# A change to a kernel

A Trainium2 kernel in raw Bass. Each change is traced through the code before it is run; then its result is given, and at the end why.

## The inputs

The reference program's inputs, by name, type and shape:

~~~text
x: float32 [6250, 256]
src: int32 [106250]
dst: int32 [106250]
L0_gnn_W_l: float32 [256, 256]
L0_gnn_W_r: float32 [256, 256]
L0_gnn_att: float32 [4, 64]
L0_gnn_bias: float32 [256]
L0_gnn_W1: float32 [256, 256]
L0_gnn_b1: float32 [256]
L0_gnn_W2: float32 [256, 256]
L0_gnn_b2: float32 [256]
L0_gnn_gamma1: float32 [256]
L0_gnn_beta1: float32 [256]
L0_gnn_gamma2: float32 [256]
L0_gnn_beta2: float32 [256]
L0_ffn_Wg: float32 [256, 8]
L0_ffn_bg: float32 [8]
L0_ffn_W1: float32 [8, 256, 512]
L0_ffn_b1: float32 [8, 512]
L0_ffn_W2: float32 [8, 512, 256]
L0_ffn_b2: float32 [8, 256]
~~~

## The kernel

This version passes the check below. Parts that the changes do not touch are left out, as marked.

~~~python
# ... lines 1 to 3 stand in the diff
from concourse import mybir
F32 = mybir.dt.float32
BF16 = mybir.dt.bfloat16
F32R = mybir.dt.float32r
I32 = mybir.dt.int32
U32 = mybir.dt.uint32
ALU = mybir.AluOpType
ACT = mybir.ActivationFunctionType
AX = mybir.AxisListType
P = 128
N = 6250
D = 256
DH = D // P
H = 4
C = D // H
# ... lines 19 to 21 left out
NEG = 2.0 ** 100
EDGES = 106250
NT = (N + P - 1) // P
# ... lines 25 to 29 left out
T = 32
NU = T // 2
NCH = (UNITS + NU - 1) // NU
# ... lines 33 to 36 left out
FULLQ = EDGES // (P * P)
# ... lines 38 to 45 left out
XC = C + 2
XW = H * XC
XRW = XW + H
PARTS = 2
E = 8
HID = 512
# ... lines 52 to 58 stand in the diff
BATCH = 2 * P
BATCHES = (N + BATCH - 1) // BATCH
REGION = (BATCHES + 1) * BATCH
SLOT_STEPS = (K * N + E * (BATCH - 1)) // BATCH
ZW = D + 1
def link_on(dve, k):
    def link(ins):
        k.linked += 1
        ins.then_inc(k.chain, 1)
        dve.wait_ge(k.chain, k.linked)
# ... lines 69 to 73 left out
def give_root(nc, k, act, root, var):
    k.given += 1
    act.wait_ge(k.var_ready, k.given)
    nc.scalar.activation(root, var, ACT.Sqrt).then_inc(k.root_ready, 1)
# ... lines 78 to 88 left out
def wait_past(engine, semaphore, value):
    if isinstance(value, int) and value <= 0:
        return
    engine.wait_ge(semaphore, value)
def gate_views(row):
    f, b = H * (T + 1), H * T
    cut = lambda at, n: row[:, at:at + n].rearrange("p (h t) -> p h t", h=H)
    return cut(0, f), cut(f, f), cut(2 * f, b), cut(2 * f + b, b)
class Program:
    pass
def heads_of(row):
    return row.rearrange("p (h w) -> p h w", w=XC)
def prepare_edges(nc, k):
    with ExitStack() as ctx:
        sb = lambda name, shape, dt=F32: ctx.enter_context(nc.sbuf_tensor(name, shape, dt))
        sem = lambda name: ctx.enter_context(nc.semaphore(name))
# ... lines 105 to 137 left out
        first = sb("p_first", [NCH, T + 2])
# ... lines 139 to 153 left out
        with nc.Block() as block:
            @block.sync
            def _(sp):
# ... lines 157 to 160 left out
                for a, name in enumerate((k.dst, k.src)):
                    at = FULLQ * P * P
                    if ROWS_LAST:
                        sp.dma_start(rows_i[0:ROWS_LAST, a, FULLQ, :],
                                     name[at:at + ROWS_LAST * P].rearrange("(p e) -> p e", e=P)).then_inc(loaded, 16)
                        at += ROWS_LAST * P
                    if EDGES_LAST:
                        sp.dma_start(rows_i[ROWS_LAST:ROWS_LAST + 1, a, FULLQ, 0:EDGES_LAST],
                                     name[at:EDGES].rearrange("(p e) -> p e", p=1)).then_inc(loaded, 16)
# ... lines 170 to 196 left out
            def _(act):
# ... lines 198 to 217 left out
            def _(pool):
# ... lines 219 to 233 left out
            def _(dve):
# ... lines 235 to 254 left out
                nc.vector.tensor_tensor(below[:, :, :], edge[:, None, :].to_broadcast([P, Q, NT - 1]),
                                        last_f[:, :, None].to_broadcast([P, Q, NT - 1]), ALU.is_gt).then_inc(patterned, 1)
# ... lines 257 to 288 left out
                for n in (1, 2, 4, 8):
                    at = min(n, NU - 1 - n)
# ... lines 291 to 298 left out
                nc.vector.tensor_tensor(rel[:, :, :], slot_f[:, 0], blk_at[:, :, None].to_broadcast([P, SG, P]),
                                        ALU.subtract).then_inc(rel_ready, 1)
# ... lines 301 to 309 left out
                nc.vector.tensor_scalar(cut_bf[:, :, 1:P], cut_bf[:, :, 1:P], -NEG, None, ALU.mult).then_inc(rel_ready, 1)
# ... lines 311 to 320 left out
                for g in range(2):
                    n = min(4, SG - 4 * g)
                    at = slice(4 * g * P, (4 * g + n) * P)
                    dve.wait_ge(turned, 2 + g)
                    nc.vector.tensor_scalar(k.neg_rel[:, at], rel_ps[:, g, 0:n * P], -1.0, None, ALU.mult)
                for g in range(2):
                    n = min(4, SG - 4 * g)
                    at = slice(4 * g * P, (4 * g + n) * P)
# ... lines 329 to 354 left out
            def _(pe):
# ... lines 356 to 397 left out
def project_nodes(nc, k):
    RING = 4
    ROWS = 8
    AHEAD = RING - 1
    TURN = LN_HALF - AHEAD
    with ExitStack() as ctx:
        sb = lambda name, shape, dt=F32: ctx.enter_context(nc.sbuf_tensor(name, shape, dt))
        pb = lambda name, shape: ctx.enter_context(nc.psum_tensor(name, shape, F32))
        sem = lambda name: ctx.enter_context(nc.semaphore(name))
        x_all, w_ext, mean, rstd, tmp = k.x_all, k.w_ext, k.ln_mean, k.ln_rstd, k.ln_tmp
# ... lines 408 to 411 left out
        parts = sb("xr_parts", [P, ROWS, PARTS, XRW])
# ... lines 413 to 417 left out
        z_ready, zt_done, zt_taken = sem("n_z"), sem("n_zt"), sem("n_zt_taken")
# ... lines 419 to 422 left out
        with nc.Block() as block:
            @block.sync
            def _(sp):
                def store(t, s):
# ... lines 427 to 429 left out
                    sp.dma_start(k.xr_rows[bass.ds(row, P), :], parts[:, s].rearrange("p a w -> p (a w)")).then_inc(stored[s], 16)
# ... lines 431 to 440 left out
            def _(pool):
# ... lines 442 to 447 left out
            def _(dve):
                link = link_on(dve, k)
                def normalise(t, s):
                    s %= RING
                    wait_past(dve, zt_done, t - (RING - 1))
                    if not isinstance(t, int) or t >= RING:
                        dve.wait_ge(z_kept[s], (t - s) * (16 // RING))
                    nc.vector.tensor_scalar(z_sb[:, s, :], x_all[:, bass.ds(t, 1), :], mean[:, bass.ds(t, 1)],
                                            rstd[:, bass.ds(t, 1)], ALU.subtract, ALU.mult).then_inc(z_ready, 1)
                def self_logits(t, s, between=lambda: None):
# ... lines 458 to 463 left out
                    nc.vector.tensor_reduce(xr_sb[:, s, XW:XRW], heads_of(g_sb[:, b, :]), AX.X, ALU.add).then_inc(xr_full, 1)
                    if not isinstance(t, int) or t >= 1:
                        low_part(t - 1, (s - 1) % ROWS)
                def low_part(t, s):
                    dve.wait_ge(high_ready, t + 1)
                    nc.vector.tensor_tensor(parts[:, s, 1, :].bitcast(F32R), xr_sb[:, s, :], parts[:, s, 0, :], ALU.subtract).then_inc(low_ready, 1)
# ... lines 470 to 487 left out
            def _(act):
                def take_zt(t, s):
# ... lines 490 to 492 left out
                    nc.scalar.copy(zt_sb[:, s % 2], zt_ps[:, s % 2, 0:D].rearrange("p (h n) -> p h n", h=2)).then_inc(zt_taken, 1)
# ... lines 494 to 502 left out
                def high_part(t, s):
                    act.wait_ge(xr_full, t + 1)
                    nc.scalar.copy(parts[:, s, 0, :].bitcast(F32R), xr_sb[:, s, :]).then_inc(high_ready, 1)
                take_zt(0, 0)
                def both(t, s):
                    take_zt(t + 1, (s + 1) % ROWS)
                    take_x(t, s)
# ... lines 510 to 517 left out
            def _(pe):
                def turn(t, s):
                    pe.wait_ge(z_ready, t + 1)
# ... lines 521 to 534 left out
                def both(t, s):
                    turn(t + 1, (s + 1) % RING)
                    project(t, s % 2)
                tiles(pe, NTP - 1, RING, RING, both)
                project(NTP - 1, (NTP - 1) % 2)
def pack_blocks(nc, k, link, rows, bits, bit):
    flat = rows[:, :, :].rearrange("o c h -> o (c h)")
# ... lines 542 to 561 left out
def attend(nc, k):
    QT = 4
    QUADS = T // QT
    RING = 2 * NU
    LEAD = 5
# ... lines 567 to 574 left out
    with ExitStack() as ctx:
        sb = lambda name, shape, dt=F32: ctx.enter_context(nc.sbuf_tensor(name, shape, dt))
        pb = lambda name, shape: ctx.enter_context(nc.psum_tensor(name, shape, F32))
        sem = lambda name: ctx.enter_context(nc.semaphore(name))
# ... lines 579 to 656 left out
        with nc.Block() as block:
            @block.gpsimd
            def _(pool):
# ... lines 660 to 672 left out
                def step(c, p):
                    for h in range(NU):
                        more = h + LEAD >= NU
                        if has_logits(c + more):
                            gather(c + more, (p + more) % 2, (h + LEAD) % NU)
# ... lines 678 to 682 left out
            def _(sp):
                def loads(c, p):
# ... lines 685 to 687 left out
                    for j in range(QUADS):
# ... lines 689 to 693 left out
                        if j % 2 == 0:
                            wait_past(sp, far_n_ready, c * QUADS + (j - 2))
                            at = (c * T + j * QT) * P
                            sp.dma_start(rel_bc[:, j // 2 % 2].rearrange("p q t e -> p (q t e)"),
                                         k.rel_rows[bass.ds(at, 2 * QT * P)].partition_broadcast(P)).then_inc(rel_in[j // 2 % 2], 16)
# ... lines 699 to 710 left out
            def _(act):
                def indices(c, half):
                    nc.scalar.copy(idx[:, half, :], k.src_e[:, bass.ds(c * T, T)]).then_inc(idx_ready, 1)
                def near_nodes(c, j):
# ... lines 715 to 717 left out
                    nc.scalar.activation(far_n[:, :, :], rel_bc[:, j // 2 % 2, j % 2], ACT.Abs, bias=k.neg_col[:, 0:1]).then_inc(far_n_ready, 1)
                def hot_nodes(c, j):
                    act.wait_ge(far_n_ready, c * QUADS + (j + 1))
                    wait_past(act, f_done, c * NU + 2 * (j - 1))
                    nc.scalar.activation(hot_n[:, j % 2], far_n[:, :, :], ACT.Relu, scale=-1.0,
                                         bias=k.one[:, 0:1]).then_inc(hot_n_ready, 1)
                def near_edges(c, j):
# ... lines 725 to 728 left out
                    for u in range(QT):
                        nc.scalar.activation(far_e[:, u, :], k.iota_row[:, :], ACT.Abs,
                                             bias=near_rel[:, j * QT + u:j * QT + u + 1]).then_inc(far_e_ready, 1)
                def hot_edges(c, j):
                    act.wait_ge(far_e_ready, c * (T + 1) + ((j + 1) * QT + 1))
                    wait_past(act, sum_done, c * NU + 2 * (j - 1))
                    nc.scalar.activation(hot_e[:, j % 2], far_e[:, :, :], ACT.Relu, scale=-1.0,
                                         bias=k.one[:, 0:1]).then_inc(hot_e_ready, 1)
# ... lines 737 to 745 left out
                def side_masks(c):
                    for i in range(2):
                        nc.scalar.activation(side[:, i], rel_r[:, bass.ds(c - 1, 1), :].rearrange("p o e -> p (o e)"),
                                             ACT.Abs, scale=-1.0, bias=ends[:, i, bass.ds(c - 1, 1)]).then_inc(sides_ready, 1)
                    act.wait_ge(sides_ready, 3 * c - 1)
                    nc.scalar.activation(side[:, :, :], side[:, :, :], ACT.Copy, scale=-NEG).then_inc(sides_ready, 1)
# ... lines 752 to 762 left out
                def step(c):
                    soft_in = softmax_in(c)
                    if isinstance(c, int):
                        other, ring = (c + 1) % 2, xl_e[:, (c + 1) % 2 * T:(c + 1) % 2 * T + T, :]
                    else:
                        other = ring_half(mybir.EngineType.Activation, c)[1]
                        ring = xl_e.rearrange("p (s t) w -> p s t w", s=2)[:, bass.ds(other, 1)].rearrange("p o t w -> p (o t) w")
                        other = bass.ds(other, 1)
                    for j in range(QUADS):
                        last = j + 1 == QUADS
                        quad = (c + last, (j + 1) % QUADS) if has_logits(c + last) else None
                        edges = behind(c, 2 * j + 3, SUM)
                        if edges:
                            edges = edges[0], edges[2] // 2
                        if quad:
                            near_nodes(*quad)
                            hot_nodes(*quad)
                        if has_logits(c):
                            own_logits(c, 2 * j)
                        if soft_in and j == 0:
                            take_rows(c)
                        if soft_in and j == 3:
                            weights(c, ring)
                        if edges:
                            near_edges(*edges)
                            hot_edges(*edges)
                        if has_logits(c):
                            own_logits(c, 2 * j + 1)
                        if soft_in and j == 0:
                            side_masks(c)
                        if soft_in and j == 2:
                            exponents(c)
                        if soft_in and j == 3:
                            fade_factor(c)
                        if j == 4 and has_logits(c + 1):
                            if not isinstance(c, int) or c > 0:
                                act.wait_ge(f_done, c * NU)
                            target = idx[:, other, :]
                            nc.scalar.copy(target if isinstance(c, int) else target.rearrange("p o t -> p (o t)"),
                                           k.src_e[:, bass.ds((c + 1) * T, T)]).then_inc(idx_ready, 1)
# ... lines 803 to 807 left out
            def _(dve):
# ... lines 809 to 833 left out
                def messages(cc, half, hh):
                    if hh == 0:
                        dve.wait_ge(exs_ready, cc + 1)
                    at = half[:, 2 * hh:2 * hh + 2, :].rearrange("p t (h w) -> p t h w", w=XC)
                    nc.vector.tensor_tensor(at[:, :, :, 0:C], at[:, :, :, 0:C], at[:, :, :, C:C + 1].to_broadcast([P, 2, H, C]),
                                            ALU.mult).then_inc(msg_ready, 1)
                def add_up(cc, hh, block, alone):
# ... lines 841 to 847 left out
                    at = k.acc[:, bass.ds(block, 1), :].rearrange("p o w -> p (o w)")
                    nc.vector.tensor_tensor(at, o_ps[:, hh % 2, 0:XW], at, ALU.add).then_inc(added, 1)
                def softmax(cc, part, block=None):
                    did = cc * SOFT
                    def done(i, ins):
                        ins.then_inc(soft, 1)
# ... lines 854 to 857 left out
                    flat = lambda a: a.rearrange("p h t -> p (h t)")
                    if part == 0:
                        wait_past(dve, faded_turned, cc)
                        node = ends[0:1, 0, bass.ds(cc, 1)]
                        nc.vector.tensor_scalar(spot[:, 0], k.iota_row[0:1, :], node, None, ALU.is_equal).then_inc(spot_ready, 1)
# ... lines 863 to 897 left out
                    if part == 3:
                        dve.wait_ge(peak_done, cc + 1)
                        first = sm_ps[0:1, P:2 * P].rearrange("p (h t) -> p h t", t=T)[:, :, 0]
# ... lines 901 to 904 left out
                    if part == 4:
                        dve.wait_ge(faded_turned, cc + 1)
                        at = k.acc[:, bass.ds(block, 1), :].rearrange("p o (h w) -> p (o h) w", w=XC)
                        done(15, nc.vector.tensor_tensor(at, at, sm_ps[:, 2:2 + H][:, :, None].to_broadcast([P, H, XC]),
                                                         ALU.mult))
                def step(c):
                    word = nc.values_load_multi_w_load_instructions(k.words[:, bass.ds(c, 1)], engines=[mybir.EngineType.DVE],
                                                                    min_val=0, max_val=2 * WORD_HALF - 1)[1][0]
                    blocks = blocks_of(word)
                    if isinstance(c, int):
                        halves = [xl_e[:, (c + b) % 2 * T:(c + b) % 2 * T + T, :] for b in range(2)]
                    else:
                        odd = word // WORD_HALF
                        halves = [xl_e.rearrange("p (s t) w -> p s t w", s=2)[:, bass.ds(s, 1)].rearrange("p o t w -> p (o t) w")
                                  for s in (odd, (odd + 1) & 1)]
                    for h in range(NU):
                        sums = behind(c, h, ADD)
                        if has_logits(c):
                            settle(c, h)
                        if sums:
                            add_up(sums[0], sums[2], blocks[h], not has_logits(c))
                        msgs = behind(c, h, MSG)
                        if msgs:
                            messages(msgs[0], halves[msgs[1] % 2], msgs[2])
                        if has_logits(c):
                            logits_of(c, h, sums)
                        if softmax_in(c) and h in (0, 2, 4, 5):
                            softmax(c - 1, (0, 2, 4, 5).index(h))
                steps_alone(dve, step)
            @block.tensor
            def _(pe):
# ... lines 936 to 993 left out
                def step(c, p):
                    for h in range(NU):
                        if has_logits(c):
                            logits_of(c, p, h)
                        if softmax_in(c) and h in (0, 2, 4):
                            softmax(c - 1, h // 2)
                        sums = behind(c, h, SUM)
                        if sums:
                            sums_of(sums[0], (p + sums[1]) % 2, sums[2])
                        if softmax_in(c) and h in (5, 6, 8):
                            softmax(c - 1, (5, 6, 8).index(h) + 3)
# ... lines 1005 to 1015 left out
def join_heads(nc, k):
    B = 2
    STEPS = (NT + B - 1) // B
    RING = 4
    with ExitStack() as ctx:
        sb = lambda name, shape, dt=F32: ctx.enter_context(nc.sbuf_tensor(name, shape, dt))
        pb = lambda name, shape: ctx.enter_context(nc.psum_tensor(name, shape, F32))
        sem = lambda name: ctx.enter_context(nc.semaphore(name))
        par = sb("j_par", [P, 2, DH])
        bias = sb("j_bias", [P, DH])
# ... lines 1026 to 1030 left out
        mean = sb("j_mean", [P, 2, B, D])
# ... lines 1032 to 1038 left out
        own_scaled, own_ready, scaled, joined, turned, kept, did = (sem("j_own_scaled"), sem("j_own_s"), sem("j_scaled"),
# ... lines 1040 to 1042 left out
        with nc.Block() as block:
            @block.sync
            def _(sp):
                def load(i, s):
                    wait_past(sp, own_ready, i - (RING - 1))
                    at = bass.ds(i * (B * P), B * P)
                    sp.dma_start(xl[:, s], k.xl_rows[at, :].rearrange("(u p) w -> p u w", p=P)).then_inc(xl_in[s], 16)
                    sp.dma_start(z[:, s], k.z_rows[at, :].rearrange("(u p) d -> p u d", p=P)).then_inc(z_in[s], 16)
                for i in range(RING):
                    load(i, i)
                with nc.allow_non_contiguous_dma(reason="one number of each feature"):
                    for i, v in enumerate((k.gamma1, k.beta1)):
                        sp.dma_start(par[:, i], v.rearrange("(h p) -> p h", p=P)).then_inc(par_in, 16)
                    sp.dma_start(bias[:, :], k.bias.rearrange("(h p) -> p h", p=P)).then_inc(par_in, 16)
                tiles(sp, STEPS, 0, RING, load, RING)
            @block.gpsimd
            def _(pool):
# ... lines 1060 to 1072 left out
            def _(dve):
# ... lines 1074 to 1081 left out
                def scale(i, s, n=B):
                    rows = k.acc[:, bass.ds(i * B, n), :].rearrange("p b (h w) -> p b h w", w=XC)[:, :, :, 0:C]
                    wait_past(dve, turned, i - 1)
                    nc.vector.tensor_tensor(heads(mean[:, s % 2, 0:n]), rows,
                                            over[:, bass.ds(i * B, n), :][:, :, :, None].to_broadcast([P, n, H, C]),
                                            ALU.mult).then_inc(scaled, 1)
                def join(i, s, n=B):
                    dve.wait_ge(own_ready, i + 1)
                    dve.wait_ge(scaled, i + 1)
# ... lines 1091 to 1102 left out
                def both(i, s):
                    scale(i, s)
                    measure(i - 2)
                    join(i, s)
# ... lines 1107 to 1114 left out
                dve.wait_ge(did, STEPS * DH)
                root = lambda var: ask_root(nc, k, dve, var)
                batch_scale(nc, link, stats, par, k.norm1, tmp, root)
            @block.scalar
            def _(act):
                act.wait_ge(par_in, 48)
                def keep(i, s):
                    act.wait_ge(turned, i + 1)
                    for h in range(DH):
                        nc.scalar.activation(k.feat[:, h, bass.ds(i * (B * P), B * P)], turn_ps[:, s % 2, h, :], ACT.Identity,
                                             bias=bias[:, h:h + 1]).then_inc(kept, 1)
# ... lines 1126 to 1128 left out
            def _(pe):
# ... lines 1130 to 1138 left out
def feed_forward(nc, k):
    with ExitStack() as ctx:
        sb = lambda name, shape, dt=F32: ctx.enter_context(nc.sbuf_tensor(name, shape, dt))
        pb = lambda name, shape: ctx.enter_context(nc.psum_tensor(name, shape, F32))
        sem = lambda name: ctx.enter_context(nc.semaphore(name))
# ... lines 1144 to 1156 left out
        with nc.Block() as block:
            @block.sync
            def _(sp):
# ... lines 1160 to 1167 left out
                sp.dma_start(k.x1[:, 0:whole, :], k.x[0:whole * P, :].rearrange("(t p) d -> p t d", p=P)).then_inc(k.x1_in, 16)
                sp.dma_start(k.x1[0:N - whole * P, whole, :], k.x[whole * P:N, :]).then_inc(k.x1_in, 16)
            @block.vector
            def _(dve):
                link = link_on(dve, k)
                dve.wait_ge(w_in, after_join + 96)
                def add(c, s):
                    dve.wait_ge(down_done, c + 1)
                    dve.wait_ge(normed, 2 * c + 2)
                    for h in range(DH):
                        at = k.feat[:, h, bass.ds(c * W, W)]
                        nc.vector.scalar_tensor_tensor(at, down_ps[:, s, h, 0:W], b2[:, h:h + 1], at, ALU.add,
# ... lines 1180 to 1186 left out
                root = lambda var: ask_root(nc, k, dve, var)
                batch_scale(nc, link, stats, par, k.norm2, tmp, root)
            @block.scalar
            def _(act):
                act.wait_ge(w_in, after_join + 96)
                def norm(c, s):
                    for h in range(DH):
                        at = k.feat[:, h, bass.ds(c * W, W)]
                        nc.scalar.activation(at, at, ACT.Identity, scale=k.norm1[:, 0, h:h + 1],
                                             bias=k.norm1[:, 1, h:h + 1]).then_inc(normed, 1)
                def act_up(c, s):
                    act.wait_ge(up_done, c + 1)
                    wait_past(act, down_done, c - 1)
                    for h in range(DH):
                        nc.scalar.activation(hid[:, s, h], up_ps[:, s, h, 0:W], ACT.Relu,
                                             bias=b1[:, h:h + 1]).then_inc(hid_ready, 1)
                norm(0, 0)
                norm(1, 1)
                def both(c, s):
                    norm(c + 2, s)
                    act_up(c, s)
                tiles(act, CHUNKS - 2, 3, 2, both)
# ... lines 1209 to 1212 left out
            def _(pe):
# ... lines 1214 to 1230 left out
                up(0, 0)
                def both(c, s):
                    up(c + 1, 1 - s)
                    down(c, s)
                tiles(pe, CHUNKS - 1, 2, 2, both)
# ... lines 1236 to 1242 stand in the diff
    with ExitStack() as ctx:
        sb = lambda name, shape, dt=F32: ctx.enter_context(nc.sbuf_tensor(name, shape, dt))
        pb = lambda name, shape: ctx.enter_context(nc.psum_tensor(name, shape, F32))
        sem = lambda name: ctx.enter_context(nc.semaphore(name))
        pad = k.spare[:, 0:2 * ZW].rearrange("p (u w) -> p u w", u=2)
        z = sb("r_z", [P, NT, ZW])
        at = [2 * ZW]
        def spare(shape):
            n = int(np.prod(shape))
            at[0] += n
            names = "abc"[:len(shape)]
            return k.spare[:, at[0] - n:at[0]].rearrange(f"p ({' '.join(names)}) -> p {' '.join(names)}",
                                                        **dict(zip(names[1:], shape[1:])))
        y = spare((Y_RING, DH, P))
        zt = spare((2, DH, P))
        wg = sb("r_wg", [P, DH, E])
        bg = sb("r_bg", [1, E])
        bg_all = sb("r_bg_all", [1, G, E])
        ones = sb("r_ones", [P, P])
        below = sb("r_below", [P, P])
# ... lines 1263 to 1268 stand in the diff
        which = sb("r_which", [P, G, E])
        chosen = sb("r_chosen", [P, K, G, E])
        either = sb("r_either", [P, G, E])
        rank = sb("r_rank", [P, G, E])
        best = sb("r_best", [P, G])
        total = sb("r_total", [P, E, G])
        before = sb("r_before", [P, E, G])
        ahead = sb("r_ahead", [P, E, G])
        opened = sb("r_opened", [P, E, G])
        count = sb("r_count", [P, E])
        place = sb("r_place", [P, K, G])
# ... lines 1280 to 1282 left out
        region = sb("r_region", [P, E])
# ... lines 1284 to 1289 left out
        slot_f = sb("r_slot_f", [1, 2, SLOT_STEPS])
        y_ps = pb("r_y_ps", [P, Y_RING, 512])
        zt_ps = pb("r_zt_ps", [P, 2, 512])
        score_ps = pb("r_score_ps", [P, 2, 512])
        rank_ps = pb("r_rank_ps", [P, 2, 256])
# ... lines 1295 to 1301 stand in the diff
            @block.sync
            def _(sp):
                sp.dma_start(wg[:, :, :], k.Wg.rearrange("(h p) e -> p h e", p=P)).then_inc(w_in, 16)
                sp.dma_start(bg[:, :], k.bg.rearrange("(o e) -> o e", o=1)).then_inc(w_in, 16)
                for g in range(len(GROUPS)):
                    a, b = FIRST[g], FIRST[g + 1]
                    whole = b if tokens(b - 1) == P else b - 1
                    sp.wait_ge(summed, b)
                    sp.dma_start(k.acc_rows[a * P:whole * P, :].rearrange("(t p) d -> p t d", p=P),
                                 k.x1[:, a:whole, :]).then_inc(kept, 16)
                    if whole < b:
                        sp.dma_start(k.acc_rows[whole * P:N, :], k.x1[0:tokens(whole), whole, :]).then_inc(kept, 16)
# ... lines 1314 to 1323 left out
                for u in range(2):
                    sp.dma_start(k.acc_rows[N + u * P:N + (u + 1) * P, :], pad[:, u, 0:D]).then_inc(pads_stored, 16)
                sp.wait_ge(pads_stored, 32 * (E + 2))
                sp.wait_ge(kept, 16 * (len(GROUPS) + (NTAIL < P)))
            @block.scalar
            def _(act):
                def norm(t):
                    n = tokens(t)
                    wait_past(act, y_turned, t - (Y_RING - 1))
                    for h in range(DH):
                        nc.scalar.activation(y[:, t % Y_RING, h, 0:n], k.feat[:, h, t * P:t * P + n], ACT.Identity,
                                             scale=k.norm2[:, 0, h:h + 1], bias=k.norm2[:, 1, h:h + 1]).then_inc(y_ready, 1)
                def take(t):
                    n = tokens(t)
                    act.wait_ge(z_turned, t + 1)
                    wait_past(act, scored, t - 1)
                    nc.scalar.copy(zt[:, t % 2, :, 0:n],
                                   zt_ps[:, t % 2, 0:DH * P].rearrange("p (h n) -> p h n", h=DH)[:, :, 0:n]).then_inc(z_taken, 1)
# ... lines 1342 to 1357 stand in the diff
                def turn_y(t):
                    n = tokens(t)
                    pe.wait_ge(y_ready, 2 * t + 2)
                    wait_past(pe, summed, t - (Y_RING - 1))
                    for h in range(DH):
                        last = nc.tensor.transpose(y_ps[0:n, t % Y_RING, h * P:(h + 1) * P], y[:, t % Y_RING, h, 0:n], k.ident[:, :])
                    last.then_inc(y_turned, 1)
                def turn_z(t):
                    n = tokens(t)
                    pe.wait_ge(z_ready, t + 1)
# ... lines 1368 to 1371 left out
                def biases(g):
                    n = GROUPS[g]
                    nc.tensor.matmul(score_ps[:, g % 2, 0:n * E], ones[0:1, :], bg_all[:, 0:n, :].rearrange("o t e -> o (t e)"),
                                     start=True, stop=False, skip_group_check=True)
                def score(g, t):
                    n, i = tokens(t), t - FIRST[g]
                    pe.wait_ge(z_taken, t + 1)
                    for h in range(DH):
                        last = nc.tensor.matmul(score_ps[0:n, g % 2, i * E:(i + 1) * E], zt[:, t % 2, h, 0:n], wg[:, h, :],
# ... lines 1381 to 1387 stand in the diff
                    spans = [(0, whole, P)] + [(whole, n, tokens(FIRST[g] + whole))] * (whole < n)
                    for a, b, m in spans:
                        nc.tensor.matmul(rank_ps[:, 0, a * E:b * E], below[0:m, :], flat[0:m, a * E:b * E], start=True, stop=True)
                        last = nc.tensor.matmul(rank_ps[:, 1, a * E:b * E], ones[0:m, :], flat[0:m, a * E:b * E], start=True, stop=True)
                    last.then_inc(ranked, 1)
                for t in tiles_of(0):
                    turn_y(t)
                pe.wait_ge(w_in, before_route + 32)
# ... lines 1396 to 1401 stand in the diff
                        if i < len(tiles_of(g)):
# ... lines 1403 to 1409 stand in the diff
                link(nc.vector.memset(ones[:, :], 1.0))
                nc.vector.tensor_scalar(below[:, :], k.iota_row[:, :], k.iota_col[:, 0:1], None, ALU.is_gt)
                nc.vector.tensor_scalar(expert[:, :], k.iota_row[:, 0:E], float(-E), None, ALU.add)
                nc.vector.tensor_scalar(region[:, :], k.iota_row[:, 0:E], float(REGION), None, ALU.mult)
                nc.vector.tensor_scalar(steps_of[:, :], k.iota_row[0:1, 0:BATCHES], float(BATCH), None, ALU.mult)
                nc.vector.memset(stats[:, NT - 1:NT, :], 0.0)
                nc.vector.memset(total[:, :, :], 0.0)
                nc.vector.memset(opened[:, :, :], 1.0)
                link(nc.vector.memset(count[:, :], 0.0))
                link(nc.vector.memset(opened[:, :, 0:1], 0.0))
                dve.wait_ge(iotas, 1)
                link(nc.vector.tensor_copy(z[:, :, D:ZW], ids_i[:, :, None]))
                dve.wait_ge(w_in, before_route + 32)
                nc.vector.tensor_copy(bg_all[:, :, :], bg[:, None, :].to_broadcast([1, G, E])).then_inc(biased, 1)
                dve.wait_ge(k.x1_in, 32)
                def add(t):
                    n = tokens(t)
                    dve.wait_ge(y_turned, t + 1)
                    nc.vector.tensor_tensor(k.x1[0:n, t, :], y_ps[0:n, t % Y_RING, 0:D], k.x1[0:n, t, :], ALU.add).then_inc(summed, 1)
                def measure_row(t):
# ... lines 1430 to 1440 stand in the diff
                    at, half = slice(FIRST[g], FIRST[g + 1]), D // 2
                    st, var, square = stats[:, at], tmp[:, 0, at], tmp[:, 1, at]
                    dve.wait_ge(measured, FIRST[g + 1])
                    nc.vector.tensor_tensor(square, st[:, :, 2], st[:, :, 5], ALU.add)
                    link(nc.vector.tensor_tensor(var, st[:, :, 1], st[:, :, 4], ALU.subtract))
                    link(nc.vector.tensor_tensor(var, var, var, ALU.mult))
                    link(nc.vector.tensor_scalar(var, var, 0.25, None, ALU.mult))
                    link(nc.vector.scalar_tensor_tensor(var, square, 0.5 / half, var, ALU.mult, ALU.add))
                    k.asked += 1
                    asked[g] = k.asked
                    nc.vector.tensor_scalar(var, var, EPS, None, ALU.add).then_inc(k.var_ready, 1)
                    link(nc.vector.tensor_tensor(mean[:, at], st[:, :, 1], st[:, :, 4], ALU.add))
                    link(nc.vector.tensor_scalar(mean[:, at], mean[:, at], 0.5, None, ALU.mult))
                def inverse(g):
# ... lines 1455 to 1505 stand in the diff
                        nc.vector.tensor_scalar(pad[:, u, D:ZW], k.iota_col[:, 0:1], float(N + u * P), None, ALU.add)
                def close():
                    nc.vector.tensor_copy(pad_at[:, :], region[0:1, :]).then_inc(pads_ready, 1)
                    link(nc.vector.scalar_tensor_tensor(count[:, :], k.iota_row[:, 0:E], float(-REGION), region[:, :], ALU.mult,
                                                        ALU.add))
                    link(nc.vector.tensor_tensor(past[:, 0:BATCHES, :], count[0:1, None, :].to_broadcast([1, BATCHES, E]),
                                                 steps_of[:, :, None].to_broadcast([1, BATCHES, E]), ALU.is_gt))
                    link(nc.vector.tensor_reduce(nt[:, :], past[:, 0:BATCHES, :].rearrange("p j e -> p e j"), AX.X, ALU.add))
# ... lines 1514 to 1516 left out
                    spread_s = lambda a: a[:, None, :].to_broadcast([1, SLOT_STEPS, E])
                    link(nc.vector.tensor_tensor(past[:, :, :], slots[:, :, None].to_broadcast([1, SLOT_STEPS, E]),
                                                 spread_s(end), ALU.is_ge))
                    link(nc.vector.tensor_reduce(slot_f[:, 1], past[:, :, :], AX.X, ALU.add))
                    link(nc.vector.tensor_tensor(past[:, :, :], past[:, :, :], spread_s(jump), ALU.mult))
                    link(nc.vector.tensor_reduce(slot_f[:, 0], past[:, :, :], AX.X, ALU.add))
# ... lines 1523 to 1545 stand in the diff
                nc.gpsimd.iota(ids_i[:, :], [[P, NT]], base=0, channel_multiplier=1).then_inc(iotas, 1)
                for g in range(len(GROUPS)):
                    pool.wait_ge(rows_ready, g + 1)
                    pool.sem_inc(k.taken, 1)
                    for t in tiles_of(g):
                        n = tokens(t)
# ... lines 1552 to 1555 left out
def apply_experts(nc, k):
    RING = 4
    with ExitStack() as ctx:
        pb = lambda name, shape: ctx.enter_context(nc.psum_tensor(name, shape, F32))
        sb = lambda name, shape, dt=F32: ctx.enter_context(nc.sbuf_tensor(name, shape, dt))
        sem = lambda name: ctx.enter_context(nc.semaphore(name))
        space = [k.features, 0]
        def work(shape):
            n = int(np.prod(shape))
            at = space[0][:, space[1]:space[1] + n]
            space[1] += n
            names = "abcd"[:len(shape)]
            return at.rearrange(f"p ({' '.join(names)}) -> p {' '.join(names)}", **dict(zip(names[1:], shape[1:])))
        space[1] = E * D
# ... lines 1570 to 1573 left out
        y = work((RING, 2, D))
# ... lines 1575 to 1578 left out
        y_ps = pb("x_y_ps", [P, 2, 2, D])
# ... lines 1580 to 1587 left out
        with nc.Block() as block:
            @block.sync
            def _(sp):
# ... lines 1591 to 1600 left out
            def _(pool):
# ... lines 1602 to 1613 left out
            def _(pe):
# ... lines 1615 to 1648 left out
                def step(s, q):
                    e = experts_of(mybir.EngineType.PE, s, 1)[0]
                    up(s + 1, q + 1)
                    turn_z(s + 2, q + 2)
                    down(s, q, e)
# ... lines 1654 to 1660 left out
            def _(act):
# ... lines 1662 to 1665 left out
                def gelu(s, q, e):
                    wait_past(act, down_done, s - 1)
                    for j in range(HC):
                        if j % 2 == 0:
                            act.wait_ge(up_done, 2 * s + (j // 2 + 1))
                        nc.scalar.activation(hid[:, q % 2, j], hid_ps[:, q % 2, j], ACT.Gelu,
                                             bias=be1[:, bass.ds(e, 1), j:j + 1].rearrange("p o j -> p (o j)")).then_inc(hid_ready, 1)
# ... lines 1673 to 1677 left out
                def step(s, q):
                    gelu(s, q, experts_of(mybir.EngineType.Activation, s, 1)[0])
                    take_zt(s + 2, q)
# ... lines 1681 to 1685 left out
            def _(dve):
# ... lines 1687 to 1696 left out
def give_out(nc, k):
# ... lines 1698 to 1702 left out
    with nc.Block() as block:
        @block.sync
        def _(sp):
# ... lines 1706 to 1708 left out
        def _(act):
# ... lines 1710 to 1714 left out
def graph_ffn_kernel(nc, *args):
# ... lines 1716 to 1733 left out
    k.disp_rows = dram("disp_rows", [E * REGION + BATCH, ZW])
    k.acc_rows = dram("acc_rows", [N + BATCH, D])
    with ExitStack() as ctx:
# ... lines 1737 to 1745 left out
        k.chain, k.linked = ctx.enter_context(nc.semaphore("chain")), 0
        k.var_ready, k.root_ready, k.asked, k.given = (ctx.enter_context(nc.semaphore("var_ready")),
                                                       ctx.enter_context(nc.semaphore("root_ready")), 0, 0)
        ring = k.ring[:, :, :].rearrange("p t w -> p (t w)")
        k.x_all = ring[:, 0:NTP * D].rearrange("p (t d) -> p t d", d=D)
        k.features, k.spare = ring[:, 0:DH * COLS], ring[:, DH * COLS:]
        k.feat = k.features.rearrange("p (h n) -> p h n", h=DH)
        k.x1 = k.acc[:, :, :].rearrange("p b w -> p (b w)")[:, 0:NT * D].rearrange("p (t d) -> p t d", d=D)
# ... lines 1754 to 1810 left out
~~~

## The check

Each version is built for the chip and then run in the instruction-level simulator with its race detector on. The run must end, and the outputs must be finite and agree with the reference within bounds. A version can fail by a data race, a semaphore race, a deadlock, NaN or inf, wrong values, a read of memory that it has not written, or a refusal by the build. The simulator fills memory that was never written with NaN and refuses most reads of bytes that still belong to an earlier tile.

## Change 1, to the kernel above

~~~diff
--- before.py
+++ after.py
@@ -1,3 +1,4 @@
+import itertools
 from contextlib import ExitStack
 import concourse.bass as bass
 import numpy as np
@@ -52,7 +53,7 @@
 HC = HID // P
 K = 2
 R = 125
-GROUPS = (4, 5, 5, 7, 7, 7, 7, 7)
+GROUPS = (3, 5, 7, 7, 7, 7, 7, 6)
 assert sum(GROUPS) == NT
 W = 2 * R
 CHUNKS = N // W
@@ -1236,7 +1237,10 @@
                 down(CHUNKS - 1, (CHUNKS - 1) % 2)
 def route_tokens(nc, k):
     G = max(GROUPS)
+    LAST = len(GROUPS) - 1
     FIRST = [sum(GROUPS[:g]) for g in range(len(GROUPS) + 1)]
+    CHOICE, STEPS = 12, 22
+    half_of = lambda g: GROUPS[g] // 2
     Y_RING = 3
     tokens = lambda t: min(P, N - t * P)
     tiles_of = lambda g: range(FIRST[g], FIRST[g + 1]) if 0 <= g < len(GROUPS) else ()
@@ -1263,6 +1267,7 @@
         stats = spare((NT, 6))
         mean = sb("r_mean", [P, NT])
         rstd = sb("r_rstd", [P, NT])
+        shift = spare((NT,))
         tmp = sb("r_tmp", [P, 2, NT])
         left = sb("r_left", [P, G, E])
         mark = sb("r_mark", [P, G, E])
@@ -1295,7 +1300,7 @@
         w_in, before_route, iotas = k.par_in, 48 + 96, sem("r_iotas")
         y_ready, y_turned, summed, measured = sem("r_y_s"), sem("r_y_turned"), sem("r_summed"), sem("r_measured")
         z_ready, z_turned, z_taken, scored = sem("r_z_s"), sem("r_z_turned"), sem("r_z_taken"), sem("r_scored")
-        biased, masked, ranked, routed = sem("r_biased"), sem("r_masked"), sem("r_ranked"), sem("r_routed")
+        biased, scaled, ranked, routed = sem("r_biased"), sem("r_scaled"), sem("r_ranked"), sem("r_routed")
         rows_ready, kept, scattered = sem("r_rows_s"), sem("r_kept"), sem("r_scattered")
         pads_ready, pads_stored = sem("r_pads"), sem("r_pads_stored")
         with nc.Block() as block:
@@ -1342,16 +1347,29 @@
                 def root(g):
                     at = slice(FIRST[g], FIRST[g + 1])
                     give_root(nc, k, act, tmp[:, 1, at], tmp[:, 0, at])
+                def normalise(t):
+                    n, g = tokens(t), max(g for g in range(len(GROUPS)) if FIRST[g] <= t)
+                    act.wait_ge(scaled, g + 1)
+                    nc.scalar.activation(z[0:n, t, 0:D], k.x1[0:n, t, :], ACT.Identity, scale=rstd[0:n, t:t + 1],
+                                         bias=shift[0:n, t:t + 1]).then_inc(z_ready, 1)
+                def both(g):
+                    for i in range(G + 1):
+                        if i < len(tiles_of(g)):
+                            normalise(tiles_of(g)[i])
+                        if i + 2 < len(tiles_of(g + 1)):
+                            norm(tiles_of(g + 1)[i + 2])
+                        if 1 <= i <= len(tiles_of(g)):
+                            take(tiles_of(g)[i - 1])
                 for t in tiles_of(0):
                     norm(t)
                 root(0)
                 for g in range(len(GROUPS)):
-                    for i in range(G):
-                        if i < len(tiles_of(g + 1)):
-                            norm(tiles_of(g + 1)[i])
-                        if i < len(tiles_of(g)):
-                            take(tiles_of(g)[i])
-                    if g + 1 < len(GROUPS):
+                    for t in tiles_of(g + 1)[0:2]:
+                        norm(t)
+                    if g == 1:
+                        root(1)
+                    both(g)
+                    if 1 <= g < LAST:
                         root(g + 1)
             @block.tensor
             def _(pe):
@@ -1381,7 +1399,7 @@
                                                 start=False, stop=(h == DH - 1), skip_group_check=True)
                     last.then_inc(scored, 1)
                 def ranks(g):
-                    pe.wait_ge(masked, g + 1)
+                    pe.wait_ge(routed, g * STEPS + CHOICE)
                     flat = either[:, :, :].rearrange("p t e -> p (t e)")
                     n = GROUPS[g]
                     whole = n if tokens(FIRST[g + 1] - 1) == P else n - 1
@@ -1396,6 +1414,8 @@
                 pe.wait_ge(biased, 1)
                 for g in range(len(GROUPS)):
                     biases(g)
+                    if g == 1:
+                        ranks(0)
                     for i in range(G + 1):
                         if i < len(tiles_of(g + 1)):
                             turn_y(tiles_of(g + 1)[i])
@@ -1403,7 +1423,10 @@
                             turn_z(tiles_of(g)[i])
                         if 1 <= i <= len(tiles_of(g)):
                             score(g, tiles_of(g)[i - 1])
-                    ranks(g)
+                        if 2 <= g < LAST and i == half_of(g + 1):
+                            ranks(g - 1)
+                ranks(LAST - 1)
+                ranks(LAST)
             @block.vector
             def _(dve):
                 link = link_on(dve, k)
@@ -1430,11 +1453,14 @@
                     n = tokens(t)
                     dve.wait_ge(summed, t + 1)
                     nc.vector.bn_stats(stats[0:n, t, :], k.x1[0:n, t, :]).then_inc(measured, 1)
-                def sum_up(g):
-                    for t in tiles_of(g):
+                def sum_up(g, between=()):
+                    between = iter(between)
+                    for i, t in enumerate(tiles_of(g)):
                         add(t)
-                        if t > FIRST[g]:
+                        if i:
                             measure_row(t - 1)
+                        for _ in range(next(between, 0)):
+                            next(chain)
                     measure_row(FIRST[g + 1] - 1)
                 asked = {}
                 def spread(g):
@@ -1455,51 +1481,73 @@
                     at = slice(FIRST[g], FIRST[g + 1])
                     dve.wait_ge(k.root_ready, asked[g])
                     inverse_root(nc, link, rstd[:, at], tmp[:, 0, at], tmp[:, 1, at])
-                def normalise(g):
-                    for t in tiles_of(g):
-                        n = tokens(t)
-                        nc.vector.tensor_scalar(z[0:n, t, 0:D], k.x1[0:n, t, :], mean[0:n, t:t + 1], rstd[0:n, t:t + 1],
-                                                ALU.subtract, ALU.mult).then_inc(z_ready, 1)
-                STEPS = 22
-                def step_of(g):
-                    def step(i, ins):
-                        ins.then_inc(routed, 1)
-                        dve.wait_ge(routed, g * STEPS + i)
-                    return step
+                    nc.vector.scalar_tensor_tensor(shift[:, at], mean[:, at], -1.0, rstd[:, at], ALU.mult, ALU.mult).then_inc(scaled, 1)
                 def choose(g):
-                    step, n = step_of(g), GROUPS[g]
+                    n = GROUPS[g]
+                    done = lambda i: wait_past(dve, routed, g * STEPS + i)
                     spread_e = lambda a: a[:, 0:n, None].to_broadcast([P, n, E])
                     experts = expert[:, None, :].to_broadcast([P, n, E])
                     dve.wait_ge(scored, FIRST[g + 1])
                     score = score_ps[:, g % 2, 0:n * E].rearrange("p (t e) -> p t e", e=E)
                     for i in range(K):
-                        step(6 * i + 1, nc.vector.tensor_reduce(best[:, 0:n], score, AX.X, ALU.max))
-                        step(6 * i + 2, nc.vector.tensor_tensor(mark[:, 0:n, :], score, spread_e(best), ALU.is_ge))
-                        step(6 * i + 3, nc.vector.tensor_tensor(which[:, 0:n, :], mark[:, 0:n, :], experts, ALU.mult))
-                        step(6 * i + 4, nc.vector.tensor_reduce(best[:, 0:n], which[:, 0:n, :], AX.X, ALU.min))
-                        step(6 * i + 5, nc.vector.tensor_tensor(chosen[:, i, 0:n], experts, spread_e(best), ALU.is_equal))
+                        done(6 * i)
+                        nc.vector.tensor_reduce(best[:, 0:n], score, AX.X, ALU.max).then_inc(routed, 1)
+                        yield
+                        done(6 * i + 1)
+                        nc.vector.tensor_tensor(mark[:, 0:n, :], score, spread_e(best), ALU.is_ge).then_inc(routed, 1)
+                        yield
+                        done(6 * i + 2)
+                        nc.vector.tensor_tensor(which[:, 0:n, :], mark[:, 0:n, :], experts, ALU.mult).then_inc(routed, 1)
+                        yield
+                        done(6 * i + 3)
+                        nc.vector.tensor_reduce(best[:, 0:n], which[:, 0:n, :], AX.X, ALU.min).then_inc(routed, 1)
+                        yield
+                        done(6 * i + 4)
+                        nc.vector.tensor_tensor(chosen[:, i, 0:n], experts, spread_e(best), ALU.is_equal).then_inc(routed, 1)
+                        yield
+                        done(6 * i + 5)
                         if i == 0:
-                            step(6, nc.vector.scalar_tensor_tensor(left[:, 0:n, :], chosen[:, 0, 0:n], -NEG, score, ALU.mult, ALU.add))
+                            nc.vector.scalar_tensor_tensor(left[:, 0:n, :], chosen[:, 0, 0:n], -NEG, score, ALU.mult,
+                                                           ALU.add).then_inc(routed, 1)
                             score = left[:, 0:n, :]
-                    step(12, nc.vector.tensor_tensor(either[:, 0:n, :], chosen[:, 0, 0:n], chosen[:, 1, 0:n], ALU.add))
-                    nc.vector.memset(best[:, :], 0.0).then_inc(masked, 1)
+                        else:
+                            nc.vector.tensor_tensor(either[:, 0:n, :], chosen[:, 0, 0:n], chosen[:, 1, 0:n], ALU.add).then_inc(routed, 1)
+                        yield
                 def places(g):
-                    step, n = step_of(g), GROUPS[g]
+                    n = GROUPS[g]
+                    done = lambda i: dve.wait_ge(routed, g * STEPS + i)
+                    flat = lambda a: a[:, :, :].rearrange("p e t -> p (e t)")
                     dve.wait_ge(ranked, g + 1)
-                    flat = lambda a: a[:, :, :].rearrange("p e t -> p (e t)")
-                    step(13, nc.vector.tensor_copy(total[:, :, 0:n], rank_ps[:, 1, 0:n * E].rearrange("p (t e) -> p e t", e=E)))
-                    step(14, nc.vector.tensor_tensor_scan(flat(before), flat(opened), flat(total), 0.0, ALU.mult, ALU.add))
-                    step(15, nc.vector.tensor_tensor(ahead[:, :, 0:n], before[:, :, 0:n], total[:, :, 0:n], ALU.subtract))
-                    step(16, nc.vector.tensor_tensor(rank[:, 0:n, :], rank_ps[:, 0, 0:n * E].rearrange("p (t e) -> p t e", e=E),
-                                                     ahead[:, :, 0:n].rearrange("p e t -> p t e"), ALU.add))
-                    step(17, nc.vector.tensor_tensor(rank[:, 0:n, :], rank[:, 0:n, :],
-                                                     region[:, None, :].to_broadcast([P, n, E]), ALU.add))
-                    step(18, nc.vector.tensor_tensor(region[:, :], region[:, :], before[:, :, G - 1], ALU.add))
+                    nc.vector.tensor_copy(total[:, :, 0:n], rank_ps[:, 1, 0:n * E].rearrange("p (t e) -> p e t", e=E)).then_inc(routed, 1)
+                    yield
+                    done(13)
+                    nc.vector.tensor_tensor_scan(flat(before), flat(opened), flat(total), 0.0, ALU.mult, ALU.add).then_inc(routed, 1)
+                    yield
+                    done(14)
+                    nc.vector.tensor_tensor(ahead[:, :, 0:n], before[:, :, 0:n], total[:, :, 0:n], ALU.subtract).then_inc(routed, 1)
+                    yield
+                    done(15)
+                    nc.vector.tensor_tensor(rank[:, 0:n, :], rank_ps[:, 0, 0:n * E].rearrange("p (t e) -> p t e", e=E),
+                                            ahead[:, :, 0:n].rearrange("p e t -> p t e"), ALU.add).then_inc(routed, 1)
+                    yield
+                    done(16)
+                    nc.vector.tensor_tensor(rank[:, 0:n, :], rank[:, 0:n, :], region[:, None, :].to_broadcast([P, n, E]),
+                                            ALU.add).then_inc(routed, 1)
+                    yield
+                    done(17)
+                    nc.vector.tensor_tensor(region[:, :], region[:, :], before[:, :, G - 1], ALU.add).then_inc(routed, 1)
+                    yield
                     for i in range(K):
-                        step(19 + 2 * i, nc.vector.tensor_tensor(which[:, 0:n, :], rank[:, 0:n, :], chosen[:, i, 0:n], ALU.mult))
-                        step(20 + 2 * i, nc.vector.tensor_reduce(place[:, i, 0:n], which[:, 0:n, :], AX.X, ALU.add))
+                        done(18 + 2 * i)
+                        nc.vector.tensor_tensor(which[:, 0:n, :], rank[:, 0:n, :], chosen[:, i, 0:n], ALU.mult).then_inc(routed, 1)
+                        yield
+                        done(19 + 2 * i)
+                        nc.vector.tensor_reduce(place[:, i, 0:n], which[:, 0:n, :], AX.X, ALU.add).then_inc(routed, 1)
+                        yield
+                    done(22)
                     nc.vector.tensor_copy(idx[:, FIRST[g]:FIRST[g + 1], :].rearrange("p t j -> p j t"),
                                           place[:, :, 0:n]).then_inc(rows_ready, 1)
+                    yield
                 def fill():
                     nc.vector.memset(pad[:, :, 0:D], 0.0)
                     for u in range(2):
@@ -1523,23 +1571,28 @@
                     link(nc.vector.scalar_tensor_tensor(slot_f[:, 0], slots, float(BATCH), slot_f[:, 0], ALU.mult, ALU.add))
                     link(nc.vector.tensor_scalar(k.slots[:, 0], slot_f[:, 0], float(E * REGION), None, ALU.min))
                     link(nc.vector.tensor_scalar(k.slots[:, 1], slot_f[:, 1], float(E - 1), None, ALU.min))
+                def shares(n, parts):
+                    return [n * (i + 1) // parts - n * i // parts for i in range(parts)]
                 sum_up(0)
                 spread(0)
                 inverse(0)
-                normalise(0)
+                sum_up(1)
                 for g in range(len(GROUPS)):
-                    more = g + 1 < len(GROUPS)
-                    if more:
-                        sum_up(g + 1)
-                        spread(g + 1)
-                    else:
+                    chain = itertools.chain(choose(g), places(g))
+                    if 1 <= g <= LAST - 2:
+                        first = half_of(g + 2)
+                        sum_up(g + 2, shares(CHOICE, first) + shares(STEPS - CHOICE + 1, GROUPS[g + 2] - first))
+                    for _ in chain:
+                        pass
+                    if g == 0:
+                        spread(1)
+                        inverse(1)
+                        sum_up(2)
+                    if g + 2 <= LAST:
+                        spread(g + 2)
+                        inverse(g + 2)
+                    if g == LAST - 1:
                         fill()
-                    choose(g)
-                    if more:
-                        inverse(g + 1)
-                    places(g)
-                    if more:
-                        normalise(g + 1)
                 close()
             @block.gpsimd
             def _(pool):
~~~

### Trace

1. Hunks in order.
   - `GROUPS` becomes (3,5,7,7,7,7,7,6). The sum is 49 = NT, G stays 7, and FIRST is 0,3,8,15,22,29,36,43,49.
   - `LAST`=7, `CHOICE, STEPS = 12, 22` and `half_of` are new.
   - `shift`, 49 floats, is carved from `k.spare`.
   - Semaphore `masked` goes and `scaled` comes.
   - The z normalisation moves from vector to scalar, and the scalar loops and the place of `root` change.
   - Tensor: `ranks` waits on `routed` and is delayed by a group.
   - Vector: `sum_up` interleaves generator steps; `choose` and `places` become generators; `inverse` writes `shift`; the main loop is reordered and `fill` is moved.

2. New operands. `shift` is fp32 [P,49] in SBUF, and `shift[0:n, t:t+1]` is a legal per-partition bias. ACTIVATE computes func(scale*in+bias), so z = x*rstd - mean*rstd, which equals the old formula. `spare((NT,))` gives "p (a) -> p a", a plain view. The growth is 196 bytes.

3. Does scalar read x1, rstd and shift before they exist? `normalise` waits `scaled >= g+1`. That increment sits on the op writing shift, which follows `spread(g)`, whose `measured` wait follows the adds to x1. The tail of `inverse_root` is not printed, but its result was read next by vector before as well. The id column was written with `link` earlier. The gpsimd scatter waits `rows_ready`, which lies behind `ranked`, `scored`, `z_taken` and `z_ready`, so the scalar write of z is covered.

4. `routed` counts. `choose` makes 12 increments and 12 yields; `places` makes 10 increments (13 to 22) and 11 yields. The shares total 12+11 = 23, so `next(chain)` never exhausts it. `done(12)` is absent before increment 13, but `dve.wait_ge(ranked, g + 1)` stands there, and tensor raised `ranked` only after `pe.wait_ge(routed, g * STEPS + CHOICE)`. The increments are therefore ordered.

5. PSUM reuse. Can `biases(g)` overwrite score bank g%2 under `choose(g-2)`?
   - biases(2) follows ranks(0), which waits routed >= 12.
   - biases(3) follows ranks(1) at g=2, i=3, which waits routed >= 34.
   - biases(7) follows ranks(5) at g=6, which waits routed >= 122.

   Each proves that the reader has finished. `rank_ps` is rewritten by ranks(g) only after choose(g), whose `done(0)` waits for g*22, past places(g-1). `either` is next written after the `ranked` wait of the previous group. No conflict remains here.

6. Deadlock, first trips. Scalar does norm(0..2), root(0), norm(3), norm(4), then both(0). Vector does sum_up(0), spread(0) and inverse(0), giving scaled=1, then sum_up(1). Tensor alternates turn_y(3+i), turn_z(i), score(i-1). norm(5) needs y_turned>=3, which holds. norm(6) needs 4, which turn_y(3) gives. norm(7) needs 5, from turn_y(4). Scores reach 3, so choose(0) runs and ranks(0) at g=1 opens. Scalar sits at root(1) until spread(1), which comes after chain 0; that chain needs only work already issued on scalar. Progress holds.

7. Middle trip, vector g=1. add(15), add(16), add(17) carry 4,4,4 steps of choose(1), which needs scored>=8, supplied in tensor g=1. add(18) needs turn_y(18), issued at tensor g=2, i=3 just before ranks(1). turn_y(18) needs summed>=16, which add(15) gives. ranks(1) then frees places(1). turn_y(19) comes after it and add(19) needs it. No cycle.

8. Last trips. Vector g=5 runs sum_up(7) with shares over 3 and 3 tiles, while tensor g=6 puts ranks(5) at i=3. inverse(7) at vector g=5 needs root(7), after scalar both(6), which needs scaled>=7 from inverse(6) at g=4. Then ranks(6) waits choose(6) and ranks(7) waits choose(7), which follows places(6). Roots are given in the order asked. The pipeline ends.

9. What of the shapes now that sizes are not monotone? `places` writes `total[:, :, 0:n]` but scans the whole of `flat(total)` over G=7 columns, and takes `before[:, :, G - 1]` as the group's sum. The only clearing printed is `nc.vector.memset(total[:, :, :], 0.0)`, once, at the start. Before the change the sizes were 4,5,5,7,7,..., never falling, so columns beyond n were always still zero. Now groups of 3 and 5 see zeros, but the last has n=6 after a group with n=7.

10. By hand for g=7. Columns 0..5 get tiles 43..48; column 6 keeps tile 42's counts from g=6. `opened` is 1 except at t=0, so the scan at t=6 adds the stale count. `ahead` and `rank` use 0:n only, so real tokens are placed correctly. Increment 18 then does `region += before[:, :, 6]`, too large by tile 42's count per expert. Tile 42 has 128 tokens and K=2 choices, about 256 entries over 8 experts, roughly 32 each. The excess cannot be zero for all of them.

11. Does anything use region after that? `close` does: `nc.vector.tensor_copy(pad_at[:, :], region[0:1, :])` fixes where pad rows start, and `count` = region - e*REGION sets how many batches are processed. Pads now start at true end + excess. The rows of `disp_rows` between the true end and the pad start are reached by neither the token scatter nor the pads.

12. Are those rows read? The inflated count lies within nt*256, so the batches for the expert cover the hole whatever the rounding. `disp_rows` is a DRAM tensor, and the printed code expects pad stores to complete batches: `wait_ge(pads_stored, 32 * (E + 2))` counts exactly E+2 pairs of 128-row pads, with no general prefill. The expert loads are not printed, but they are driven by `k.slots` from these counts. The never-written rows hold NaN, in the features and in the id column that directs rows to acc_rows.

13. Remaining places. `fill` at g=6 still precedes `close`, which raises `pads_ready`; moving it earlier changes no later reader. In the final `ranks`, whole=5 and tile 48 has 106 rows, so its spans are right. Removing the memset of `best` loses only the old signal, replaced by `routed`.

14. Weighing. Synchronisation and space appear sound. The stale column in `total` is certain on every schedule and leaves holes inside the dispatched regions. The first consequence forecast is a read of DRAM rows never written, in apply_experts. It may be reported as NaN instead, because those bytes are NaN-filled. Merely wrong finite values are less likely.

Verdict before the run: it reads memory that it has not written, or goes out of bounds (chance of passing: 4 in 100).

### Result

The version produced NaN or inf.

~~~text
NonfiniteError: disp_rows has 10280 nan elements, 15.625%
~~~

## Trying a fix

Steps 9 to 12 found it. 10280 / 257 (`ZW`) is 40 rows; 15.625% makes the checked view 65792 = 256 * 257 elements, one `BATCH`. The 40 rows match a gap left by tile 42's stale column. The region sum must stop at column `n - 1`.

~~~diff
--- before.py
+++ after.py
@@ -1536,5 +1536,5 @@
                     yield
                     done(17)
-                    nc.vector.tensor_tensor(region[:, :], region[:, :], before[:, :, G - 1], ALU.add).then_inc(routed, 1)
+                    nc.vector.tensor_tensor(region[:, :], region[:, :], before[:, :, n - 1], ALU.add).then_inc(routed, 1)
                     yield
                     for i in range(K):
~~~

Column `n - 1` of `before` holds the sum of exactly this group's tiles, and `opened` restarts the scan at each expert's first column, so stale columns past it reach nothing that is read. Pads then start where the tokens end. No count, wait or buffer changes. The remaining risk is a second fault in the expert stage, which the NaN may have hidden; the traced synchronisation makes that unlikely. Chance of passing: 90 in 100.

The patched version passed the check.

The run confirms that ending the sum at `n - 1` removes the NaN; the patched version was not run on a chip. The patch cures the fault and gives up nothing: `GROUPS`, the waits and the overlap stay as the change set them. The scan still passes over stale columns of `total`, but no printed line reads `before` there. The run does not show that the 40 rows were tile 42's; that is inferred.

## Why change 1 failed

The rule comes from the code: `places` writes `0:n` of `total`, so a column past `n` is zero only if no earlier group was larger. Taking `before[:, :, G - 1]` as the group's sum rests on that. The old sizes never fell, and the one `memset` at the start was enough. Read at `n - 1`, the sum needs no such condition.

A chip would be harmed too (not run): unwritten DRAM gives leftover bytes, as features and as the token id. How the id is used later is not printed.

The trace in hindsight. The forecast was right about the cause, a read of `disp_rows` rows never written; the checker reported it through the NaN fill, which step 14 allowed for. Steps 9 to 11 decided it. One step is false: step 13 says of `fill` "moving it earlier", but it ran before `choose(7)` and after `places(6)` in the old code and does so in the new. Step 12 inferred the batch loads and the use of the id column from lines left out; the message supports the load only. The patched version keeps the new waits and the new `GROUPS`, so the conclusions of steps 4 to 8 stand in the simulator.

To carry over. When group sizes change in code that writes `0:n` of a reused buffer but scans or reads its full width, check whether a smaller group ever follows a larger one, and what then stands in the columns past `n`.
